# A change to a kernel

A Trainium2 kernel in Tile. Each change is traced through the code before it is run; then its result is given, and at the end why.

## The inputs

From the reference program:

~~~python
kernel_name = 'mk_perceiver_d2_seqx_r2_9d626f'
~~~

The reference program's inputs, by name, type and shape:

~~~text
x: float32 [8, 64, 512]
ctx_1024: float32 [8, 1601, 512]
mask_BxS2_bk0: bool [8, 1601]
L0_xattn_wq: float32 [512, 512]
L0_xattn_bq: float32 [512]
L0_xattn_wk: float32 [512, 512]
L0_xattn_bk: float32 [512]
L0_xattn_wv: float32 [512, 512]
L0_xattn_bv: float32 [512]
L0_xattn_wo: float32 [512, 512]
L0_xattn_bo: float32 [512]
L0_attn_Wq: float32 [16, 32, 32]
L0_attn_Wp: float32 [512, 512]
L0_attn_bp: float32 [512]
L0_ffn_gate_w: float32 [64, 512]
L0_ffn_gate_bias: float32 [64]
L0_ffn_Wg: float32 [64, 352, 512]
L0_ffn_Wu: float32 [64, 352, 512]
L0_ffn_Wd: float32 [64, 512, 352]
L0_ffn_Sg: float32 [704, 512]
L0_ffn_Su: float32 [704, 512]
L0_ffn_Sd: float32 [512, 704]
L1_xattn_Wq: float32 [512, 512]
L1_xattn_bq: float32 [512]
L1_xattn_Wkv: float32 [512, 1024]
L1_xattn_bkv: float32 [1024]
L1_xattn_Wo: float32 [512, 512]
L1_xattn_bo: float32 [512]
L1_attn_Wq: float32 [512, 512]
L1_attn_Wk: float32 [512, 512]
L1_attn_Wv: float32 [512, 512]
L1_attn_Wo: float32 [512, 512]
L1_attn_bo: float32 [512]
L1_ffn_rhs: float32 [512, 512]
~~~

## The kernel

This version passes the check below. Parts that the changes do not touch are left out, as marked.

~~~python
import math
from contextlib import ExitStack
import concourse.bass as bass
import concourse.tile as tile
from concourse import bass_isa, mybir
from concourse.masks import make_identity
from concourse._compat import with_exitstack
F32 = mybir.dt.float32
F32R = mybir.dt.float32r
BF16 = mybir.dt.bfloat16
F16 = mybir.dt.float16
I32 = mybir.dt.int32
U8 = mybir.dt.uint8
AF = mybir.ActivationFunctionType
ALU = mybir.AluOpType
AX = mybir.AxisListType
P = 128
B, S, D = 8, 64, 512
S2 = 1601
KEYS = 1608
H, HD = 16, 32
NT = B * S // P
NC = D // P
E, I = 64, 352
I_CHUNKS = ((0, 128), (128, 128), (256, 96))
NG, GS, TOPK_GROUP, TOPK = 8, 8, 4, 8
MAX_DOUBLES = B * S * TOPK // (P + 1)
MAX_SINGLES = E
UNITS = MAX_DOUBLES + MAX_SINGLES
TILES = 2 * MAX_DOUBLES + MAX_SINGLES
DOUBLES = (12, 14, 18, MAX_DOUBLES)
SINGLES = (40, 48, MAX_SINGLES)
ROUTED_SCALE = 2.5
NEG = -1.0e30
MAGIC = 12582912.0
LN_EPS = 1e-5
INV_SQRT_HD = 1.0 / math.sqrt(HD)
KEY_CHUNKS = tuple((k, 256) for k in range(0, 1280, 256)) + ((1280, KEYS - 1280),)
KEY_TILES = tuple((k, min(P, KEYS - k)) for k in range(0, KEYS, P))
SCORE_CHUNK = KEYS // 4
CHUNKS = [(b, i) for b in range(B) for i in range(len(KEY_CHUNKS))]
EARLY = 12
FILLED = 50
NKT = len(KEY_TILES)
# ... lines 45 to 75 left out
):
    nc = tc.nc
    def sbuf(name, bufs, side=None):
        return tc.tile_pool(name=name, bufs=bufs, side=side, reuse_waits="tile")
# ... lines 80 to 82 left out
    dram = ctx.enter_context(tc.tile_pool(name="dram", bufs=1, space=bass.MemoryType.DRAM))
    ps = ctx.enter_context(tc.tile_pool(name="ps", bufs=4, space=bass.MemoryType.PSUM))
    ps2 = ctx.enter_context(tc.tile_pool(name="ps2", bufs=2, space=bass.MemoryType.PSUM))
    def bank(name, shape=(P, 512)):
        return ps.tile(list(shape), F32, tag="mm", name=name)
    def two_banks(name):
        return ps2.tile([P, 2, 512], F32, tag="half", name=name)
    turn = [0]
    def evacuate(dst, src):
        turn[0] ^= 1
        if turn[0]:
            nc.vector.tensor_copy(dst, src)
        else:
            nc.scalar.copy(dst, src)
    xs = [const.tile([P, D], F32, tag=f"x{t}", name=f"x{t}") for t in range(NT)]
    biasT = const.tile([P, 4, NC], F32, tag="biasT", name="biasT")
    ident = const.tile([P, P], F32, tag="ident", name="ident")
    make_identity(nc, ident)
    power = const.tile([P, NT], F32, tag="power", name="power")
    nc.gpsimd.memset(power, -0.5)
    causal = const.tile([P, S], F32, tag="causal", name="causal")
    upper = const.tile([P, S], F32, tag="upper", name="upper")
# ... lines 105 to 116 left out
    before = const.tile([P, NG, NG], F32, tag="before", name="before")
# ... lines 118 to 127 left out
    yT = const.tile([P, NC, NT * P], F32, tag="yT", name="yT")
    def attention_pools(stack, layer):
        wp = stack.enter_context(sbuf(f"weights{layer}", 3 if layer == 0 else 4))
        qp = stack.enter_context(sbuf(f"q{layer}", 1))
        q = qp.tile([P, NC, B, 2, S], F32, tag="qbd", name=f"qbd{layer}")
        nc.gpsimd.memset(q.rearrange("p c b h q -> p (c b h q)"), 0.0)
        return wp, q
    o_dram = dram.tile([TILES, P, D], F32, name="o_dram")
    def clear_slots(zeros):
        at = [*range(2 * DOUBLES[0], 2 * MAX_DOUBLES), *range(2 * MAX_DOUBLES + SINGLES[0], TILES)]
        while at:
            n = 1
            while n < min(8, len(at)) and at[n] == at[0] + n:
                n += 1
            nc.sync.dma_start(
                out=o_dram[at[0] : at[0] + n].rearrange("j p d -> p j d"),
                in_=zeros.unsqueeze(1).to_broadcast([P, n, D]),
            )
            del at[:n]
            yield
    def load_w(src, name):
        t = wpool.tile([P, NC, D], F32, tag="w", name=name)
        nc.sync.dma_start(out=t, in_=src.rearrange("(c p) n -> p c n", p=P))
        return t
    def load_row(i, name):
        t = brow.tile([P, D], F32, tag="brow", name=name)
        nc.sync.dma_start(out=t, in_=bias_r[i : i + 1, :].partition_broadcast(P))
        return t
    spare = [iter(())]
    def meanwhile(n):
        for _ in range(n):
            next(spare[0], None)
    def layernorm(name, row_pool=None, both=False):
        mv = small.tile([P, NT, 2], F32, tag="mv", name=f"mv_{name}")
        for t in range(NT):
            st = small.tile([P, nc.vector.BN_STATS_DIM], F32, tag="bnst", name=f"st_{name}{t}")
            nc.vector.bn_stats(st, xs[t])
            nc.vector.bn_aggr(mv[:, t, :], st)
        rstd = small.tile([P, NT], F32, tag="rstd", name=f"rstd_{name}")
        nc.gpsimd.tensor_scalar(rstd, mv[:, :, 1], LN_EPS, None, ALU.add)
        nc.gpsimd.tensor_tensor(rstd, rstd, power, ALU.pow)
        meanwhile(2)
# ... lines 170 to 172 left out
        for t in range(NT):
            y = ypool.tile(
                [P, D], F32, tag="y", name=f"y_{name}{t}", bufs=NT if row_pool else 2
            )
            nc.vector.tensor_scalar(
                y, xs[t], mv[:, t, 0:1], rstd[:, t : t + 1], ALU.subtract, ALU.mult
            )
            rows.append(y)
            if row_pool is None or both:
                pt = bank(f"yTp_{name}{t}", (P, NC, P))
                for c in range(NC):
# ... lines 184 to 186 left out
        stack.close()
        return rows
    def normalise(t, y, name):
        mv = small.tile([P, 2], F32, tag="mv1", name=f"mv_{name}{t}")
        st = small.tile([P, nc.vector.BN_STATS_DIM], F32, tag="bnst", name=f"st_{name}{t}")
        nc.vector.bn_stats(st, xs[t])
        nc.vector.bn_aggr(mv, st)
        rstd = small.tile([P, 1], F32, tag="rstd1", name=f"rstd_{name}{t}")
        nc.gpsimd.tensor_scalar(rstd, mv[:, 1:2], LN_EPS, None, ALU.add)
        nc.gpsimd.tensor_tensor(rstd, rstd, power[:, 0:1], ALU.pow)
        nc.vector.tensor_scalar(y, xs[t], mv[:, 0:1], rstd, ALU.subtract, ALU.mult)
    def put_q(psum, c, bias):
        for i in range(4):
            r = slice(32 * i, 32 * i + 32)
            dst = qbd[r, c, :, i % 2, :]
            src = psum[r, :].rearrange("p (b q) -> p b q", b=B)
            if bias is None:
                evacuate(dst, src)
            elif i % 2:
                nc.vector.tensor_scalar(dst, src, bias[r, c : c + 1], None, ALU.add)
            else:
                nc.scalar.activation(dst, src, AF.Identity, bias=bias[r, c : c + 1], scale=1.0)
    def project_T(w, srcT, c, name):
        p = bank(name)
        for k in range(NC):
            nc.tensor.matmul(
                p,
                lhsT=w[:, k, c * P : (c + 1) * P],
                rhs=srcT[:, k, :],
                start=(k == 0),
                stop=(k == NC - 1),
            )
        return p
    def project(w, srcT, t, name):
        p = bank(name)
        for k in range(NC):
            nc.tensor.matmul(
                p,
                lhsT=srcT[:, k, t * P : (t + 1) * P],
                rhs=w[:, k, :],
                start=(k == 0),
                stop=(k == NC - 1),
            )
        return p
    def add_bias_to_x(row):
        for t in range(NT):
            nc.gpsimd.tensor_tensor(xs[t], xs[t], row, ALU.add)
    k_dram = dram.tile([B, NC, P, KEYS], F32, name="k_dram")
    v_dram = dram.tile([B, KEYS, D], F32, name="v_dram")
    w_int_dram = dram.tile([D, D], BF16, name="w_int_dram")
    w_scale_dram = dram.tile([P, D], F32, name="w_scale_dram")
    def split(dst_hi, dst_lo, src, low_engine):
        nc.scalar.copy(dst_hi, src)
        low_engine.tensor_tensor(dst_lo, src, dst_hi, ALU.subtract)
    def key_value_projector(kv, order):
        w_parts = []
        for i in range(2):
            parts = [kv.tile([P, NC, D], F32R, tag=f"w{i}{h}", name=f"w1kv{i}{h}_{order[0][0]}", bufs=1) for h in "hl"]
            for k in range(NC):
                raw = kv.tile(
# ... lines 247 to 257 left out
        def stage_chunk(b, i):
            k0, n = KEY_CHUNKS[i]
            raw = kv.tile([P, NC, n], F32, tag="ctx", name=f"ctx{b}_{i}", bufs=1)
            nc.sync.dma_start(
                out=raw, in_=ctxT[b, :, k0 : k0 + n].rearrange("(c p) k -> p c k", p=P)
            )
            hi = kv.tile([P, NC, n], F32R, tag="ctxh", name=f"ctxh{b}_{i}")
            lo = kv.tile([P, NC, n], F32R, tag="ctxl", name=f"ctxl{b}_{i}")
            split(hi, lo, raw, nc.gpsimd)
            staged[b, i] = hi, lo
        def project_chunk(b, i):
            k0, n = KEY_CHUNKS[i]
            hi, lo = staged.pop((b, i))
            kst = kv.tile([P, NC, n], F32, tag="kst", name=f"kst{b}_{i}", bufs=1)
            for c in range(NC):
                p = bank(f"k{b}_{i}_{c}")
                cs = slice(c * P, c * P + P)
                for k in range(NC):
                    for m, (w, x_) in enumerate(((wk_hi, hi), (wk_hi, lo), (wk_lo, hi))):
                        nc.tensor.matmul(
                            p[:, 0:n],
                            lhsT=w[:, k, cs],
                            rhs=x_[:, k, :],
                            start=(k == 0 and m == 0),
                            stop=(k == NC - 1 and m == 2),
                        )
                nc.scalar.activation(
                    kst[:, c, :], p[:, 0:n], AF.Identity, bias=biasT[:, BT_BK1, c : c + 1], scale=1.0
                )
                yield
            nc.sync.dma_start(
                out=k_dram[b, :, :, k0 : k0 + n].rearrange("c p k -> p c k"), in_=kst
            )
            nt = (n + P - 1) // P
            vst = kv.tile([P, nt, D], F32, tag="vst", name=f"vst{b}_{i}", bufs=1)
            for j in range(nt):
# ... lines 294 to 296 left out
                for k in range(NC):
                    for m, (x_, w) in enumerate(((hi, wv_hi), (hi, wv_lo), (lo, wv_hi))):
                        nc.tensor.matmul(
                            p[0:rows, :],
                            lhsT=x_[:, k, o : o + rows],
                            rhs=w[:, k, :],
                            start=(k == 0 and m == 0),
                            stop=(k == NC - 1 and m == 2),
                        )
                    if k == 1:
                        yield
                nc.vector.tensor_copy(vst[0:rows, j, :], p[0:rows, :])
                if j < nt - 1:
                    yield
            full = n // P
            nc.sync.dma_start(
# ... lines 313 to 315 left out
            if full < nt:
                nc.sync.dma_start(
                    out=v_dram[b, k0 + full * P : k0 + n, :], in_=vst[0 : n - full * P, full, :]
                )
            yield
        def project_all():
            stage_chunk(*order[0])
            for n, at in enumerate(order):
                for piece, _ in enumerate(project_chunk(*at)):
                    if piece == 1 and n + 1 < len(order):
                        stage_chunk(*order[n + 1])
                    yield
        return project_all()
    def short_weights(pool, q, kT, b0, scale, masked, name, bufs=2):
        sc = two_banks(f"sc_{name}")
        for par in range(2):
            r = slice(64 * par, 64 * par + 64)
            for c in range(NC):
                for b2 in range(2):
                    b = b0 + b2
                    o = c * P + b2 * S
                    nc.tensor.matmul(
                        sc[:, par, o : o + S],
                        lhsT=q[r, c, b, :, :].rearrange("p h q -> p (h q)"),
                        rhs=kT[r, c, b * S : (b + 1) * S],
                        start=True,
                        stop=True,
                    )
        src = sc.rearrange("p a (g k) -> p (a g) k", k=S)
        pr = pool.tile([P, 16, S], F32, tag="pr", name=f"pr_{name}", bufs=bufs)
        if masked:
            nc.vector.tensor_tensor(
                pr, src, causal.unsqueeze(1).to_broadcast([P, 16, S]), ALU.add
            )
            src = pr
        mx = small.tile([P, 16], F32, tag="mx", name=f"mx_{name}")
        nc.vector.tensor_reduce(mx, src, AX.X, ALU.max)
        nc.vector.tensor_tensor(pr, src, mx.unsqueeze(2).to_broadcast([P, 16, S]), ALU.subtract)
        nc.scalar.activation(pr, pr, AF.Exp, scale=scale)
        sm = small.tile([P, 16], F32, tag="sm", name=f"sm_{name}")
        nc.vector.tensor_reduce(sm, pr, AX.X, ALU.add)
        nc.vector.reciprocal(sm, sm)
        nc.vector.tensor_tensor(pr, pr, sm.unsqueeze(2).to_broadcast([P, 16, S]), ALU.mult)
        return pr
    def short_output(pool, pr, v, w_out, t, name, bufs=2):
        prT = pool.tile([P, 2, NC, P], F32, tag="prT", name=f"prT_{name}", bufs=bufs)
        for par in range(2):
            pt = bank(f"prTp_{name}{par}", (P, NC, P))
            for c in range(NC):
                g = 8 * par + 2 * c
                nc.tensor.transpose(
                    pt[:, c, :], pr[:, g : g + 2, :].rearrange("p g k -> p (g k)"), ident
                )
            evacuate(prT[:, par, :, :], pt)
        yield
        po = two_banks(f"po_{name}")
        for b2 in range(2):
            r = slice(64 * b2, 64 * b2 + 64)
            for c in range(NC):
                for i in range(4):
                    par, hh = i // 2, i % 2
                    h0 = c * P + 32 * i
                    nc.tensor.matmul(
                        po[32 * i : 32 * i + 32, b2, c * S : (c + 1) * S],
                        lhsT=v[r, h0 : h0 + 32],
                        rhs=prT[r, par, c, hh * S : (hh + 1) * S],
                        start=True,
                        stop=True,
                    )
        oT = pool.tile([P, NC, P], F32, tag="oT", name=f"oT_{name}", bufs=bufs)
        for b2 in range(2):
            evacuate(
                oT[:, :, b2 * S : (b2 + 1) * S],
                po[:, b2, 0 : NC * S].rearrange("p (c q) -> p c q", c=NC),
            )
        yield
        pp = project(w_out, oT, 0, f"pp_{name}")
        nc.vector.tensor_tensor(xs[t], pp, xs[t], ALU.add)
        yield
    def short_attention(pool, kT, vs, scale, masked, w_out, name):
        def weights_of(t):
            return short_weights(pool, qbd, kT, 2 * t, scale, masked, f"{name}{t}")
        after = weights_of(0)
        meanwhile(2)
        for t in range(NT):
            pr = after
            if t + 1 < NT:
                after = weights_of(t + 1)
                meanwhile(2)
            for _ in short_output(pool, pr, vs[t], w_out, t, f"{name}{t}"):
                meanwhile(1)
            next(clearing, None)
    early_kv = ExitStack()
    kv = early_kv.enter_context(sbuf("kv0", 2, "right"))
    zeros = kv.tile([P, D], F32, tag="zeros", name="zeros", bufs=1)
    nc.gpsimd.memset(zeros, 0.0)
    clearing = clear_slots(zeros)
    with ExitStack() as stack:
        wpool, qbd = attention_pools(stack, 0)
        pool = stack.enter_context(sbuf("att0", 1))
        w_k = wpool.tile([P, NC, D], F32, tag="w", name="w0k")
        cT = pool.tile([P, NC, B * S], F32, tag="cT", name="cT")
# ... lines 418 to 428 left out
        kT = pool.tile([P, NC, B * S], F32, tag="kT", name="kT0")
# ... lines 430 to 439 left out
        for c in range(NC):
            nc.scalar.activation(
                kT[:, c, :], kp[c], AF.Identity, bias=biasT[:, BT_BK0, c : c + 1], scale=1.0
            )
        vs = []
        for t in range(NT):
            p = project(w_v, cT, t, f"v0p{t}")
            v = pool.tile([P, D], F32, tag="v", name=f"v0_{t}", bufs=NT)
# ... lines 448 to 454 left out
        add_bias_to_x(bo)
        short_attention(pool, kT, vs, INV_SQRT_HD, True, w_o, "x0")
        w_q = wpool.tile([P, NC, P], F32, tag="bd", name="a0q", bufs=1)
        nc.gpsimd.memset(w_q.rearrange("p c n -> p (c n)"), 0.0)
# ... lines 459 to 466 left out
        kT = pool.tile([P, NC, B * S], F32, tag="kT", name="kT1")
        for c in range(NC):
            p = bank(f"q1p{c}")
            nc.tensor.matmul(p, lhsT=w_q[:, c, :], rhs=yT[:, c, :], start=True, stop=True)
            nc.scalar.copy(kT[:, c, :], p)
            put_q(p, c, None)
        vs = []
        for t in range(NT):
            p = bank(f"v1p{t}")
            for c in range(NC):
                nc.tensor.matmul(
                    p[:, c * P : (c + 1) * P],
                    lhsT=yT[:, c, t * P : (t + 1) * P],
                    rhs=w_q[:, c, :],
                    start=True,
                    stop=True,
                )
            v = pool.tile([P, D], F32, tag="v", name=f"v1_{t}", bufs=NT)
            evacuate(v, p)
            vs.append(v)
        add_bias_to_x(bo)
        short_attention(pool, kT, vs, math.sqrt(HD), False, w_o, "a0")
    late_kv = ExitStack()
    with ExitStack() as stack:
        found = stack.enter_context(sbuf("found", 1))
        AHEAD = 3
# ... lines 493 to 496 left out
        gate = rt.tile([P, NC, E], F32, tag="gate", name="gate", bufs=1)
        nc.sync.dma_start(out=gate, in_=gate_wT.rearrange("(c p) e -> p c e", p=P))
        gbias = rt.tile([P, E], F32, tag="gbias", name="gbias", bufs=1)
        nc.sync.dma_start(out=gbias, in_=gate_bias.partition_broadcast(P))
        rows = layernorm("n2", rt, True)
        y_dram = dram.tile([NT * P, D], F32, name="y_dram")
        for t in range(NT):
            nc.sync.dma_start(out=y_dram[t * P : (t + 1) * P, :], in_=rows[t])
        iota_r = rt.tile([P, P], F32, tag="iota_r", name="iota_r", bufs=1)
        nc.gpsimd.iota(
            iota_r, [[1, P]], base=0, channel_multiplier=0, allow_small_or_imprecise_dtypes=True
        )
        iota_h = rt.tile([P, P], F16, tag="iota_h", name="iota_h", bufs=1)
        nc.vector.tensor_copy(iota_h, iota_r)
        token = rt.tile([P, NT], F32, tag="token", name="token", bufs=1)
        nc.gpsimd.iota(
            token, [[P, NT]], base=0, channel_multiplier=1, allow_small_or_imprecise_dtypes=True
        )
        ones = rt.tile([P, P], F32, tag="ones", name="ones", bufs=1)
        nc.gpsimd.memset(ones, 1.0)
        earlier = rt.tile([P, P], F32, tag="earlier", name="earlier", bufs=1)
# ... lines 518 to 528 left out
        for t in range(NT):
# ... lines 530 to 538 left out
            scores = rt.tile([P, E], F32, tag="scores", name=f"scores{t}")
            nc.scalar.activation(scores, pl[:, 0:E], AF.Sigmoid)
            choice = rt.tile([P, NG, GS], F32, tag="choice", name=f"choice{t}")
            choice_f = choice.rearrange("p g j -> p (g j)")
            nc.vector.tensor_tensor(choice_f, scores, gbias, ALU.add)
            top = rt.tile([P, NG, 8], F32, tag="top", name=f"top{t}")
            for g in range(NG):
                nc.vector.max(top[:, g, :], choice[:, g, :])
            gsum = rt.tile([P, NG], F32, tag="gsum", name=f"gsum{t}")
# ... lines 548 to 550 left out
            better = rt.tile([P, NG, NG], F32, tag="better", name=f"better{t}")
            equal = rt.tile([P, NG, NG], F32, tag="equal", name=f"equal{t}")
# ... lines 553 to 556 left out
            gmask = rt.tile([P, NG], F32, tag="gmask", name=f"gmask{t}")
            nc.vector.tensor_reduce(gmask, better, AX.X, ALU.add)
            nc.vector.tensor_scalar(gmask, gmask, float(TOPK_GROUP), None, ALU.is_lt)
            nc.vector.tensor_tensor(
                choice, choice, gmask.unsqueeze(2).to_broadcast([P, NG, GS]), ALU.mult
            )
            nc.vector.tensor_scalar(choice_f, choice_f, 0.0, None, ALU.add)
            best = rt.tile([P, 8], F32, tag="best", name=f"best{t}")
            nc.vector.max(best, choice_f)
            rest = rt.tile([P, E], F32, tag="rest", name=f"rest{t}")
# ... lines 567 to 569 left out
            sel = rt.tile([P, E], F32, tag="sel", name=f"sel{t}", bufs=NT)
            nc.vector.tensor_tensor(sel, rest, choice_f, ALU.not_equal)
            rw = rt.tile([P, E], F32, tag="rw", name=f"rw{t}", bufs=NT)
            nc.vector.tensor_tensor(rw, sel, scores, ALU.mult)
            den = rt.tile([P, 1], F32, tag="den", name=f"den{t}")
            nc.vector.tensor_reduce(den, rw, AX.X, ALU.add)
            nc.vector.tensor_scalar(den, den, 1e-20, None, ALU.add)
            nc.vector.reciprocal(den, den)
            nc.vector.tensor_scalar(rw, rw, den, ROUTED_SCALE, ALU.mult, ALU.mult)
# ... lines 579 to 586 left out
        begun = rt.tile([E, NT], F32, tag="begun", name="begun")
        for i in range(NT):
            nc.vector.tensor_scalar(
                begun[:, i : i + 1], pc[0:E, 0:1], float(P * i), None, ALU.is_gt
            )
        n_units = rt.tile([E, 2], F32, tag="n_units", name="n_units")
        nc.vector.tensor_tensor(n_units[:, 0:1], begun[:, 1:2], begun[:, 3:4], ALU.add)
        odd = rt.tile([E, 2], F32, tag="odd", name="odd")
# ... lines 595 to 597 left out
        nc.tensor.matmul(
            pe[0:E, 0:2], lhsT=earlier[0:E, 0:E], rhs=n_units, start=True, stop=False
        )
        nc.tensor.matmul(pe[0:E, 0:2], lhsT=ident[0:E, 0:E], rhs=n_units, start=False, stop=True)
        upto = rt.tile([E, 2], F32, tag="upto", name="upto")
        nc.vector.tensor_copy(upto, pe[0:E, 0:2])
        passed = rt.tile([E, UNITS + 2], F32, tag="passed", name="passed", bufs=1)
        for i, (u0, u1) in enumerate(((0, MAX_DOUBLES), (MAX_DOUBLES, UNITS))):
            nc.vector.tensor_scalar(
                passed[:, u0:u1], iota_r[0:E, 0 : u1 - u0], upto[:, i : i + 1], None, ALU.is_ge
            )
        nc.vector.tensor_copy(passed[:, UNITS:], n_units)
        pm = bank("meta")
        nc.tensor.matmul(
            pm[0:1, 0 : UNITS + 2], lhsT=ones[0:E, 0:1], rhs=passed, start=True, stop=True
        )
        meta = found.tile([1, UNITS + 2], I32, tag="meta", name="meta")
        nc.vector.tensor_scalar(meta[:, 0:UNITS], pm[0:1, 0:UNITS], float(E - 1), None, ALU.min)
        nc.vector.tensor_copy(meta[:, UNITS:], pm[0:1, UNITS : UNITS + 2])
        lead = rt.tile([E, 2, P], F32, tag="lead", name="lead")
        nc.vector.tensor_copy(lead, n_units.unsqueeze(2).to_broadcast([E, 2, P]))
        pb = bank("base")
        for i, (of, m) in enumerate(((0, earlier), (1, earlier), (0, ident))):
            nc.tensor.matmul(
                pb[:, i * E : (i + 1) * E],
                lhsT=lead[:, of, :],
                rhs=m[0:E, 0:E],
                start=True,
                stop=True,
            )
        base = rt.tile([P, 3, E], F32, tag="base", name="base", bufs=1)
        nc.vector.tensor_scalar(base[:, 0], pb[:, 0:E], float(2 * P), 1.0, ALU.mult, ALU.add)
        nc.vector.tensor_scalar(base[:, 1], pb[:, 2 * E : 3 * E], float(2 * P), None, ALU.mult)
        nc.vector.tensor_scalar(
            base[:, 2],
# ... lines 633 to 640 left out
        slot = found.tile([P, NT, TOPK], I32, tag="slot", name="slot")
        share = found.tile([P, NT, TOPK], F32, tag="share", name="share")
        keys = []
        ptab = bank("ptab")
        for t in range(NT):
            pp = bank(f"pos{t}")
            for i in range(t + 1):
                nc.tensor.matmul(
                    pp[:, 0:E],
                    lhsT=earlier if i == t else ones,
                    rhs=chosen[i],
                    start=(i == 0),
                    stop=(i == t),
                )
            key = rt.tile([P, E], F32, tag="key", name=f"key{t}", bufs=NT)
# ... lines 656 to 661 left out
            s8 = rt.tile([P, TOPK], F32, tag="s8", name=f"s8_{t}", bufs=NT)
            nc.vector.max(s8, key)
            keys.append((key, s8))
            nc.vector.tensor_scalar(slot[:, t, :], s8, 1.0, None, ALU.subtract)
            jr = rt.tile([P, 2, TOPK], I32, tag="jr", name=f"jr{t}")
            nc.vector.tensor_scalar(jr[:, 0, :], slot[:, t, :], 7, None, ALU.logical_shift_right)
            nc.vector.tensor_scalar(jr[:, 1, :], slot[:, t, :], P - 1, None, ALU.bitwise_and)
            jrf = rt.tile([P, 2, TOPK], F16, tag="jrf", name=f"jrf{t}")
            nc.vector.tensor_copy(jrf, jr)
            in_row = rt.tile([P, TOPK, P], F16, tag="in_row", name=f"in_row{t}")
# ... lines 672 to 677 left out
            in_tile = rt.tile([P, TOPK, TILES], F16, tag="in_tile", name=f"in_tile{t}")
# ... lines 679 to 693 left out
        table = found.tile([P, TILES], I32, tag="table", name="table")
        nc.vector.tensor_copy(table, ptab[:, 0:TILES])
        for t, (key, s8) in enumerate(keys):
            match = rt.tile([P, TOPK, E], F32, tag="match", name=f"match{t}")
# ... lines 698 to 707 left out
        for _ in clearing:
            pass
        for _ in spare[0]:
# ... lines 711 to 715 left out
        def load_expert(e, name):
            at = bass.ds(e, 1)
            w = fetched.tile([P, 2 * NC * I + 2 * D], F32, tag="we", name=f"we{name}")
            nc.sync.dma_start(out=w, in_=we0[at].rearrange("o p n -> (o p) n"))
            w2 = fetched.tile([96, D], F32, tag="we2", name=f"we2{name}")
            nc.sync.dma_start(out=w2, in_=we1[at].rearrange("o p n -> (o p) n"))
            return w, w2
        def views(w, w2):
            n = NC * I
            g, u = (w[:, i * n : (i + 1) * n].rearrange("p (c n) -> p c n", c=NC) for i in range(2))
            return (g, u), (w[:, 2 * n : 2 * n + D], w[:, 2 * n + D :], w2)
        def fetch(unit):
            e = nc.sync.value_load(meta[0:1, unit : unit + 1], min_val=0, max_val=E - 1)
            raws[unit] = load_expert(e, f"_{unit}")
            for j in tiles_of(unit):
                xg = pool.tile([P, D], F32, tag="xg", name=f"xg{j}", bufs=AHEAD + 2)
                nc.gpsimd.indirect_dma_start(
                    out=xg,
                    out_offset=None,
                    in_=y_dram,
                    in_offset=bass.IndirectOffsetOnAxis(ap=table[:, j : j + 1], axis=0),
                )
                xgs[j] = xg
        def tiles_of(unit):
            if unit < MAX_DOUBLES:
                return 2 * unit, 2 * unit + 1
            return (unit + MAX_DOUBLES,)
        def split_weights(unit):
# ... lines 744 to 746 left out
            for h in "hl":
                w = pool.tile([P, n], F32R, tag=f"we_{h}", name=f"we_{h}{unit}")
                w2 = pool.tile([96, D], F32R, tag=f"we2_{h}", name=f"we2_{h}{unit}")
# ... lines 750 to 761 left out
        def turn_x(j):
            pt = bank(f"xTp{j}", (P, NC, P))
            x = xgs.pop(j)
            for c in range(NC):
                nc.tensor.transpose(pt[:, c, :], x[:, c * P : (c + 1) * P], ident)
            hi = pool.tile([P, NC, P], F32R, tag="xTh", name=f"xTh{j}")
            lo = pool.tile([P, NC, P], F32R, tag="xTl", name=f"xTl{j}")
            nc.scalar.copy(hi, pt)
            nc.vector.tensor_tensor(lo, pt, hi, ALU.subtract)
            xTs[j] = hi, lo
        def up(j, unit):
# ... lines 773 to 785 left out
            sg = pool.tile([P, I], F32, tag="sg", name=f"sg{j}")
            nc.scalar.activation(sg, gu[:, 0, 0:I], AF.Silu)
            h = pool.tile([P, I], F32, tag="h", name=f"h{j}")
            nc.vector.tensor_tensor(h, gu[:, 1, 0:I], sg, ALU.mult)
            hs[j] = h
        def turn_h(j):
            pt = bank(f"hTp{j}", (P, 3, P))
            for ic, (i0, n) in enumerate(I_CHUNKS):
                nc.tensor.transpose(pt[0:n, ic, :], hs[j][:, i0 : i0 + n], ident)
            hi = pool.tile([P, 3, P], F32R, tag="hTh", name=f"hTh{j}")
            lo = pool.tile([P, 3, P], F32R, tag="hTl", name=f"hTl{j}")
            for r, c in ((slice(0, P), slice(0, 2)), (slice(0, 96), slice(2, 3))):
                nc.scalar.copy(hi[r, c, :], pt[r, c, :])
                nc.vector.tensor_tensor(lo[r, c, :], pt[r, c, :], hi[r, c, :], ALU.subtract)
            hs[j] = hi, lo
        def down(j, unit):
# ... lines 802 to 813 left out
            o = pool.tile([P, D], F32, tag="o", name=f"o{j}", bufs=3)
            evacuate(o, po)
            nc.sync.dma_start(out=o_dram[j], in_=o)
        def work_on(units):
# ... lines 818 to 824 left out
            for n, (j, unit) in enumerate(tiles):
# ... lines 826 to 842 left out
                for _ in range(n_steps - n_steps // 2):
                    next(steps, None)
            down(*tiles[-1])
        counts = [
# ... lines 847 to 864 left out
        for part in range(4):
            cs = slice(P * part, P * part + P)
            w_f = pool.tile([P, NC, P], F32, tag="w_f", name=f"w_f{part}")
            nc.sync.dma_start(out=w_f, in_=rhs[:, cs].rearrange("(c p) n -> p c n", p=P))
            sc = pool.tile([P, 2, P], F32, tag="wsc", name=f"wsc{part}")
            nc.vector.tensor_reduce(
                sc[:, 1], w_f.rearrange("p c n -> p n c"), AX.X, ALU.max, apply_absolute_value=True
            )
            nc.gpsimd.partition_all_reduce(sc[:, 0], sc[:, 1], P, bass_isa.ReduceOp.max)
# ... lines 874 to 880 left out
            w8 = pool.tile([P, NC, P], BF16, tag="w8", name=f"w8_{part}")
# ... lines 882 to 886 left out
        def up_shared(i, hT):
            for ic, (i0, n) in enumerate(I_CHUNKS):
# ... lines 889 to 899 left out
                sg = pool.tile([P, NT * P], F32, tag="sgs", name=f"sgs{i}_{ic}")
                nc.scalar.activation(sg[0:n, :], pg[0:n, :], AF.Silu)
                nc.vector.tensor_tensor(hT[0:n, ic, :], pu[0:n, :], sg[0:n, :], ALU.mult)
        def down_shared(i, hT):
            for t in range(NT):
                for ic, (_, n) in enumerate(I_CHUNKS):
                    nc.tensor.matmul(
                        acc[t // 2][:, t % 2, :],
                        lhsT=hT[0:n, ic, t * P : (t + 1) * P],
                        rhs=shared[i][1][ic][0:n, :],
                        start=(i == 0 and ic == 0),
                        stop=(i == 1 and ic == 2),
                    )
        shared = [views(*load_expert(E + i, f"s{i}")) for i in range(2)]
        hTs = []
        for i in range(2):
            hTs.append(pool.tile([P, 3, NT * P], F32, tag="hTs", name=f"hTs{i}", bufs=1))
            up_shared(i, hTs[i])
            down_shared(i, hTs[i])
        for t in range(NT):
            for k in range(TOPK):
                og = pool.tile([P, D], F32, tag="og", name=f"og{t}_{k}", bufs=8)
                nc.gpsimd.indirect_dma_start(
                    out=og,
                    out_offset=None,
                    in_=o_dram.rearrange("j p d -> (j p) d"),
                    in_offset=bass.IndirectOffsetOnAxis(ap=slot[:, t, k : k + 1], axis=0),
# ... lines 927 to 932 left out
    with ExitStack() as stack:
        pool = stack.enter_context(sbuf("att1", 2))
        fold = pool.tile([P, 64], F32, tag="fold", name="fold", bufs=1)
        nc.vector.tensor_tensor(fold, ident[:, 0:64], ident[:, 64:P], ALU.add)
        q_hi, q_lo = [], []
        for i in range(2):
            h = pool.tile([P, 8, 2, S], F32R, tag=f"q_hi{i}", name=f"q_hi{i}", bufs=1)
            nc.gpsimd.memset(h.rearrange("p a h q -> p (a h q)").bitcast(F32), 0.0)
            l = pool.tile([P, NC, 2, S], F32R, tag=f"q_lo{i}", name=f"q_lo{i}", bufs=1)
# ... lines 942 to 944 left out
        qT = pool.tile([P, NC, B, S], F32, tag="qT", name="qT", bufs=1)
# ... lines 946 to 948 left out
        def split_queries(b):
# ... lines 950 to 959 left out
            m8 = pool.tile([P, KEYS], U8, tag="m8", name=f"m8_{b}", bufs=1)
            nc.sync.dma_start(out=m8, in_=mask[b : b + 1, :].partition_broadcast(P))
            mb = pool.tile([P, KEYS], BF16, tag="mb", name=f"mb_{b}")
# ... lines 963 to 965 left out
        def load_unit(b, c):
            kr = pool.tile([P, KEYS], F32, tag="kr", name=f"kr{b}_{c}", bufs=1)
            nc.sync.dma_start(out=kr, in_=k_dram[b, c])
            vr = pool.tile([P, NKT, 2, 64], F32, tag="vr", name=f"vr{b}_{c}", bufs=1)
# ... lines 970 to 980 left out
        def split_pair(b, pair):
            c, par = pair // 2, pair % 2
            kr, vr = raws[b, c]
            last = KEYS - (NKT - 1) * P
            k = pool.tile([P, KEYS], F32R, tag="ks", name=f"ks{b}_{pair}", bufs=3)
            own = slice(64 * par, 64 * par + 64)
            other = slice(64 - 64 * par, P - 64 * par)
            nc.scalar.copy(k[own], kr[own])
            low = nc.gpsimd if (b, pair) >= slots[FILLED] else nc.vector
            low.tensor_tensor(k[other], kr[own], k[own], ALU.subtract)
            v = pool.tile([P, NKT, 2, 64], F32R, tag="vs", name=f"vs{b}_{pair}", bufs=3)
            for r, j in ((slice(0, P), slice(0, NKT - 1)), (slice(0, last), slice(NKT - 1, NKT))):
                split(v[r, j, 0, :], v[r, j, 1, :], vr[r, j, par], nc.gpsimd)
            units[b, pair] = k, v
        def score(b, pair, half):
            c, par = pair // 2, pair % 2
            own = slice(64 * par, 64 * par + 64)
            k = units[b, pair][0]
            if half == 0:
                probs[b, pair] = (
                    pool.tile([P, KEYS], F32, tag="s", name=f"s{b}_{pair}"),
                    small.tile([P, 2], F32, tag="mx2", name=f"mx{b}_{pair}"),
                )
            s, mx = probs[b, pair]
            sc = two_banks(f"sc{b}_{pair}_{half}")
            h0 = 2 * half * SCORE_CHUNK
            for q in range(2):
                at = slice(h0 + q * SCORE_CHUNK, h0 + (q + 1) * SCORE_CHUNK)
                nc.tensor.matmul(
                    sc[:, q, 0:SCORE_CHUNK],
                    lhsT=q_hi[b % 2][:, pair].rearrange("p h q -> p (h q)"),
                    rhs=k[:, at],
                    start=True,
                    stop=False,
                )
                nc.tensor.matmul(
                    sc[:, q, 0:SCORE_CHUNK],
                    lhsT=q_lo[b % 2][own, c].rearrange("p h q -> p (h q)"),
                    rhs=k[own, at],
                    start=False,
                    stop=True,
                )
            at = slice(h0, h0 + 2 * SCORE_CHUNK)
            nc.vector.tensor_tensor_reduce(
                out=s[:, at].rearrange("p (a k) -> p a k", a=2),
                in0=sc[:, :, 0:SCORE_CHUNK],
                in1=masks[b][:, at].rearrange("p (a k) -> p a k", a=2),
                scale=1.0,
                scalar=-3.0e38,
                op0=ALU.add,
                op1=ALU.max,
                accum_out=mx[:, half : half + 1],
            )
        def exponentiate(b, pair):
            s, mx = probs[b, pair]
            nmx = small.tile([P, 1], F32, tag="nmx", name=f"nmx{b}_{pair}")
            nc.vector.tensor_scalar(nmx, mx[:, 0:1], mx[:, 1:2], -INV_SQRT_HD, ALU.max, ALU.mult)
            den = small.tile([P, 1], F32, tag="den2", name=f"den{b}_{pair}")
            nc.scalar.activation(s, s, AF.Exp, bias=nmx, scale=INV_SQRT_HD, accum_out=den)
            probs[b, pair] = s, den
        groups = [list(enumerate(KEY_TILES))[j0 : j0 + 4] for j0 in range(0, NKT, 4)]
        def turn_s(b, pair, g):
            group = groups[g]
            s = probs[b, pair][0]
            pt = bank(f"sTp{b}_{pair}_{g}", (P, 4, P))
            for j, (k0, n) in group:
                nc.tensor.transpose(pt[0:n, j % 4, :], s[:, k0 : k0 + n], ident)
            n, m = group[-1][1][1], len(group)
            sT = pool.tile([P, 4, 2, P], F32R, tag="sT", name=f"sT{b}_{pair}_{g}", bufs=3)
            split(sT[0:n, 0:m, 0, :], sT[0:n, 0:m, 1, :], pt[0:n, 0:m, :], nc.vector)
            turned[b, pair, g] = sT
        def weigh(b, pair, g):
            sT = turned.pop((b, pair, g))
            if g == 0:
                sums[b, pair] = bank(f"po{b}_{pair}")
            for j, (_, n) in groups[g]:
                nc.tensor.matmul(
                    sums[b, pair][:, 0 : 2 * P],
                    lhsT=units[b, pair][1][0:n, j].rearrange("p a d -> p (a d)"),
                    rhs=sT[0:n, j % 4].rearrange("p a q -> p (a q)"),
                    start=(j == 0),
                    stop=(j == NKT - 1),
                )
        def add_parts(b, pair):
            ot = pool.tile([P, 2, P], F32, tag="o", name=f"o{b}_{pair}")
            nc.scalar.copy(ot.rearrange("p a q -> p (a q)"), sums[b, pair][:, 0 : 2 * P])
            sums[b, pair] = sums[b, pair], ot
        def put_heads(b, pair):
            po, ot = sums.pop((b, pair))
            den = probs.pop((b, pair))[1]
            pq = po[:, 2 * P : 2 * P + 64]
            for i in range(2):
                nc.tensor.matmul(pq, lhsT=ot[:, i], rhs=fold, start=(i == 0), stop=(i == 1))
            nc.vector.reciprocal(den, den)
            for hh in range(2):
                r = slice(S * hh, S * hh + S)
                d0 = 64 * pair + HD * hh
                nc.vector.scalar_tensor_tensor(
                    heads[b][r, pair, :],
                    pq[r, HD * hh : HD * hh + HD],
                    den[r, :],
                    bv[r, d0 : d0 + HD],
                    ALU.mult,
                    ALU.add,
                )
            del units[b, pair]
        def merge_heads(b):
            if b % 2 == 0:
                oTs[b // 2] = pool.tile([P, 2, 2, P], F32, tag="oT1", name=f"oT1_{b}")
            oT = oTs[b // 2]
            pt = bank(f"oTp{b}", (P, 2, P))
            for g in range(2):
                nc.tensor.transpose(
                    pt[:, g, :],
                    heads[b][:, 4 * g : 4 * g + 4, :].rearrange("p a d -> p (a d)"),
                    ident,
                )
            q0 = (b % 2) * S
            for g in range(2):
                evacuate(
                    oT[:, g, :, q0 : q0 + S], pt[:, g, :].rearrange("p (h q) -> p h q", h=2)
                )
            if b % 2:
                t = b // 2
                pp = project(wo1, oT.rearrange("p g h q -> p (g h) q"), 0, f"pp1_{t}")
                nc.vector.tensor_tensor(xs[t], pp, xs[t], ALU.add)
        heads = {}
        oTs = {}
        pieces_of = [NC + 2 * ((n + P - 1) // P) for _, n in KEY_CHUNKS]
        done = sum(pieces_of[i] for _, i in CHUNKS[:EARLY])
        total = sum(pieces_of[i] for _, i in CHUNKS)
        n_finish = 7 + 17 * (NT - 1)
        last = ExitStack()
        final = {}
        def prepare_finish():
            fp = final["pool"] = last.enter_context(sbuf("finish", 1, "right"))
            for n, src in (("q", a1q), ("k", a1k), ("v", a1v), ("o", a1o)):
                w = final[n] = fp.tile([P, NC, D], F32, tag=f"w{n}", name=f"a1{n}")
                nc.sync.dma_start(out=w, in_=src.rearrange("(c p) n -> p c n", p=P))
            bo = load_row(BR_BO2, "bo2")
            for t in range(NT):
                final["bo", t] = bo
            yield
            qb = final["qbd"] = fp.tile([P, NC, 2, 2, S], F32, tag="qbd", name="qbd3")
            nc.gpsimd.memset(qb.rearrange("p c b h q -> p (c b h q)"), 0.0)
            w_int = final["w_int"] = fp.tile([P, NC, D], BF16, tag="w_int", name="w_int")
            nc.sync.dma_start(out=w_int, in_=w_int_dram.rearrange("(c p) n -> p c n", p=P))
            w_scale = final["w_scale"] = fp.tile([P, D], F32, tag="w_scale", name="w_scale")
            nc.sync.dma_start(out=w_scale, in_=w_scale_dram)
            for _ in range(6):
                yield
        def finish(t):
            fp, qb = final["pool"], final["qbd"]
            y = fp.tile([P, D], F32, tag="y", name=f"y4_{t}", bufs=2)
            normalise(t, y, "n4")
            yield
            yield
            pt = bank(f"y4T{t}", (P, NC, P))
            for c in range(NC):
                nc.tensor.transpose(pt[:, c, :], y[:, c * P : (c + 1) * P], ident)
            y4T = fp.tile([P, NC, P], F32, tag="y4T", name=f"y4T{t}")
            evacuate(y4T, pt)
            yield
            def transposed(w, name):
                p = bank(name, (P, NC, P))
                for c in range(NC):
                    for k in range(NC):
                        nc.tensor.matmul(
                            p[:, c, :],
                            lhsT=w[:, k, c * P : (c + 1) * P],
                            rhs=y4T[:, k, :],
                            start=(k == 0),
                            stop=(k == NC - 1),
                        )
                return p
            p = transposed(final["q"], f"q3p{t}")
            for i in range(4):
                r = slice(32 * i, 32 * i + 32)
                evacuate(qb[r, :, :, i % 2, :], p[r].rearrange("p c (b q) -> p c b q", b=2))
            yield
            kT = fp.tile([P, NC, P], F32, tag="kT", name=f"kT3_{t}")
            evacuate(kT, transposed(final["k"], f"k3p{t}"))
            yield
            v = fp.tile([P, D], F32, tag="v", name=f"v3_{t}")
            evacuate(v, project(final["v"], y4T, 0, f"v3p{t}"))
            nc.gpsimd.tensor_tensor(xs[t], xs[t], final["bo", t], ALU.add)
            yield
            pr = short_weights(fp, qb, kT, 0, INV_SQRT_HD, True, f"a1{t}", 1)
            yield
            yield
            yield
            yield from short_output(fp, pr, v, final["o"], t, f"a1{t}", 1)
            y = fp.tile([P, D], F32, tag="y", name=f"y5_{t}", bufs=2)
            normalise(t, y, "n5")
            scale = small.tile([P, 1], F32, tag="yscale", name=f"yscale{t}")
            nc.vector.tensor_reduce(scale, y, AX.X, ALU.max, apply_absolute_value=True)
            nc.vector.tensor_scalar(scale, scale, 1e-12, 1.0 / 127.0, ALU.max, ALU.mult)
            inv = small.tile([P, 1], F32, tag="yinv", name=f"yinv{t}")
            nc.vector.reciprocal(inv, scale)
            nc.vector.tensor_scalar(y, y, inv, 127.0, ALU.mult, ALU.min)
            nc.vector.tensor_scalar(y, y, -127.0, MAGIC, ALU.max, ALU.add)
            nc.vector.tensor_scalar(y, y, MAGIC, None, ALU.subtract)
            yield
            yield
            pt = bank(f"qTp{t}", (P, NC, P))
            for c in range(NC):
                nc.tensor.transpose(pt[:, c, :], y[:, c * P : (c + 1) * P], ident)
            q8 = fp.tile([P, NC, P], BF16, tag="q8", name=f"q8_{t}")
            nc.scalar.copy(q8, pt)
            yield
            pp = project(final["w_int"], q8, 0, f"pf{t}")
            nc.vector.scalar_tensor_tensor(y, pp, scale, final["w_scale"], ALU.mult, ALU.mult)
            nc.vector.tensor_tensor(y, y, xs[t], ALU.add)
            nc.sync.dma_start(out=out[t * P : (t + 1) * P, :], in_=y)
            yield
        def all_pieces():
            yield from pieces
            late_kv.close()
            yield from prepare_finish()
            for t in range(NT - 1):
                yield from finish(t)
        stream = all_pieces()
        def fill(n):
            nonlocal done
            for _ in range(n):
                next(stream, None)
                done += 1
        layernorm("n3")
        with sbuf("wq1", 1) as qpool:
            for half in range(2):
                w_q = qpool.tile([P, NC, 2 * P], F32, tag="wq", name=f"w1q{half}")
                cs = slice(half * 2 * P, (half + 1) * 2 * P)
                nc.sync.dma_start(out=w_q, in_=w1q[:, cs].rearrange("(c p) n -> p c n", p=P))
                for c in range(2):
                    nc.scalar.activation(
# ... lines 1216 to 1218 left out
                        bias=biasT[:, BT_BQ1, 2 * half + c : 2 * half + c + 1],
                        scale=1.0,
                    )
        bo = load_row(BR_BO1, "bo1")
# ... lines 1223 to 1225 left out
        probs, turned, sums = {}, {}, {}
        slots = [(b, pair) for b in range(B) for pair in range(8)]
        fill(20)
        n_early = done
        def ahead(n):
            if n < len(slots):
                b, pair = slots[n]
                if pair == 0:
                    split_queries(b)
                if pair % 2 == 0:
                    load_unit(b, pair // 2)
        ahead(0)
        split_pair(*slots[0])
        ahead(1)
        split_pair(*slots[1])
        ahead(2)
        for half in range(2):
            score(*slots[0], half)
        exponentiate(*slots[0])
        for n, now in enumerate(slots):
            b, pair = now
            if pair == 0:
                heads[b] = pool.tile([P, 8, HD], F32, tag="heads", name=f"heads{b}")
            if n < FILLED:
                goal = n_early + (n + 1) * (total - n_early) // FILLED
            else:
                goal = total + (n + 1 - FILLED) * n_finish // (len(slots) - 1 - FILLED)
            n_fill = goal - done
            def part(i):
                fill(n_fill * (i + 1) // 6 - n_fill * i // 6)
            after = slots[n + 1] if n + 1 < len(slots) else None
            if after:
                score(*after, 0)
            part(0)
            if after:
                score(*after, 1)
                exponentiate(*after)
            turn_s(*now, 0)
            part(1)
            turn_s(*now, 1)
            weigh(*now, 0)
            if n + 2 < len(slots):
                split_pair(*slots[n + 2])
            ahead(n + 3)
            part(2)
            turn_s(*now, 2)
            turn_s(*now, 3)
            weigh(*now, 1)
            part(3)
            weigh(*now, 2)
            weigh(*now, 3)
            add_parts(*now)
            part(4)
            put_heads(*now)
            if pair == 7:
                merge_heads(b)
            part(5)
        for _ in finish(NT - 1):
            pass
        last.close()
def _laid_out(a):
    import numpy as np
    a = {k: np.asarray(v) for k, v in a.items()}
    f = np.ascontiguousarray
    z = {}
    z["x"] = f(a["x"].reshape(B * S, D))
    pad = KEYS - S2
    z["ctxT"] = np.pad(a["ctx_1024"].transpose(0, 2, 1), ((0, 0), (0, 0), (0, pad)))
    z["ctx0T"] = f(a["ctx_1024"][:, :S].transpose(2, 0, 1).reshape(D, B * S))
    z["mask"] = np.pad(a["mask_BxS2_bk0"], ((0, 0), (0, pad)), constant_values=True)
    cols = [a["L0_xattn_bq"], a["L0_xattn_bk"], a["L1_xattn_bq"], a["L1_xattn_bkv"][:D]]
    z["bias_t"] = f(np.stack([c.reshape(NC, P).T for c in cols], 1))
# ... lines 1298 to 1315 left out
    def up(w, shared):
        w = np.concatenate([w, shared.reshape(2, I, D)])
        return f(w.transpose(0, 2, 1).reshape(E + 2, NC, P, I).transpose(0, 2, 1, 3))
    wd = np.concatenate([a["L0_ffn_Wd"], a["L0_ffn_Sd"].reshape(D, 2, I).transpose(1, 0, 2)])
    wd = wd.transpose(0, 2, 1)
# ... lines 1321 to 1337 left out
    z["rhs"] = f(a["L1_ffn_rhs"])
    return z
def kernel(**inputs):
    import numpy as np
    import concourse.bacc as bacc
    from concourse.bass_utils import run_bass_kernel_spmd
    nc = bacc.Bacc("TRN2", target_bir_lowering=False, num_devices=1)
    arrays, args = {}, []
    for name, a in _laid_out(inputs).items():
        arrays[f"in_{name}"] = a
        dt = mybir.dt.from_np(a.dtype)
        args.append(nc.dram_tensor(f"in_{name}", a.shape, dt, kind="ExternalInput").ap())
    out = nc.dram_tensor("out_0", (B * S, D), F32, kind="ExternalOutput").ap()
    with tile.TileContext(nc) as tc:
        perceiver(tc, *args, out)
    r = run_bass_kernel_spmd(nc, [arrays], core_ids=[0])
    return np.asarray(r.results[0]["out_0"]).reshape(B, S, D)
~~~

## The check

Each version is built for the chip and then run in the instruction-level simulator with its race detector on. The run must end, and the outputs must be finite and agree with the reference within bounds. A version can fail by a data race, a semaphore race, a deadlock, NaN or inf, wrong values, a read of memory that it has not written, or a refusal by the build. The simulator fills memory that was never written with NaN and refuses most reads of bytes that still belong to an earlier tile. Tile gives a tile its slot at its first write; tiles of one tag take their slots in the order in which the code first writes them, while other ready work may be reordered; a deadlock over slots is found when the kernel is built.

## Change 1, to the kernel above

~~~diff
--- before.py
+++ after.py
@@ -348,13 +348,16 @@
                 pr, src, causal.unsqueeze(1).to_broadcast([P, 16, S]), ALU.add
             )
             src = pr
+            yield
         mx = small.tile([P, 16], F32, tag="mx", name=f"mx_{name}")
         nc.vector.tensor_reduce(mx, src, AX.X, ALU.max)
         nc.vector.tensor_tensor(pr, src, mx.unsqueeze(2).to_broadcast([P, 16, S]), ALU.subtract)
         nc.scalar.activation(pr, pr, AF.Exp, scale=scale)
+        yield
         sm = small.tile([P, 16], F32, tag="sm", name=f"sm_{name}")
         nc.vector.tensor_reduce(sm, pr, AX.X, ALU.add)
         nc.vector.reciprocal(sm, sm)
+        yield
         nc.vector.tensor_tensor(pr, pr, sm.unsqueeze(2).to_broadcast([P, 16, S]), ALU.mult)
         return pr
     def short_output(pool, pr, v, w_out, t, name, bufs=2):
@@ -394,7 +397,12 @@
         yield
     def short_attention(pool, kT, vs, scale, masked, w_out, name):
         def weights_of(t):
-            return short_weights(pool, qbd, kT, 2 * t, scale, masked, f"{name}{t}")
+            steps = short_weights(pool, qbd, kT, 2 * t, scale, masked, f"{name}{t}")
+            while True:
+                try:
+                    next(steps)
+                except StopIteration as end:
+                    return end.value
         after = weights_of(0)
         meanwhile(2)
         for t in range(NT):
@@ -1165,13 +1173,15 @@
             evacuate(v, project(final["v"], y4T, 0, f"v3p{t}"))
             nc.gpsimd.tensor_tensor(xs[t], xs[t], final["bo", t], ALU.add)
             yield
-            pr = short_weights(fp, qb, kT, 0, INV_SQRT_HD, True, f"a1{t}", 1)
-            yield
+            pr = yield from short_weights(
+                fp, qb, kT, 0, INV_SQRT_HD, True, f"a1{t}", 1
+            )
             yield
             yield
             yield from short_output(fp, pr, v, final["o"], t, f"a1{t}", 1)
             y = fp.tile([P, D], F32, tag="y", name=f"y5_{t}", bufs=2)
             normalise(t, y, "n5")
+            yield
             scale = small.tile([P, 1], F32, tag="yscale", name=f"yscale{t}")
             nc.vector.tensor_reduce(scale, y, AX.X, ALU.max, apply_absolute_value=True)
             nc.vector.tensor_scalar(scale, scale, 1e-12, 1.0 / 127.0, ALU.max, ALU.mult)
@@ -1242,6 +1252,7 @@
         for half in range(2):
             score(*slots[0], half)
         exponentiate(*slots[0])
+        turn_s(*slots[0], 0)
         for n, now in enumerate(slots):
             b, pair = now
             if pair == 0:
@@ -1253,33 +1264,37 @@
             n_fill = goal - done
             def part(i):
                 fill(n_fill * (i + 1) // 6 - n_fill * i // 6)
-            after = slots[n + 1] if n + 1 < len(slots) else None
+            before_, after = slots[n - 1] if n else None, slots[n + 1] if n + 1 < len(slots) else None
             if after:
                 score(*after, 0)
             part(0)
+            if before_:
+                put_heads(*before_)
+            turn_s(*now, 1)
             if after:
                 score(*after, 1)
                 exponentiate(*after)
-            turn_s(*now, 0)
             part(1)
-            turn_s(*now, 1)
             weigh(*now, 0)
             if n + 2 < len(slots):
                 split_pair(*slots[n + 2])
             ahead(n + 3)
+            if before_ and pair == 0:
+                merge_heads(b - 1)
+            turn_s(*now, 2)
             part(2)
-            turn_s(*now, 2)
+            weigh(*now, 1)
             turn_s(*now, 3)
-            weigh(*now, 1)
             part(3)
             weigh(*now, 2)
+            if after:
+                turn_s(*after, 0)
+            part(4)
             weigh(*now, 3)
             add_parts(*now)
-            part(4)
-            put_heads(*now)
-            if pair == 7:
-                merge_heads(b)
             part(5)
+        put_heads(*slots[-1])
+        merge_heads(B - 1)
         for _ in finish(NT - 1):
             pass
         last.close()
~~~

### Trace

1. The diff, hunk by hunk.
 - `short_weights` gains three `yield`s: one inside `if masked:`, one after the Exp, one after the reciprocal. It touches `sc` (ps2, tag half, 2 bufs), `pr`, and `mx` and `sm` in `small`.
 - `weights_of` drives that generator to its end and returns `end.value`.
 - `finish` replaces a call plus three `yield`s by `yield from short_weights` plus two `yield`s, and adds one `yield` after `normalise(t, y, "n5")`.
 - Before the slot loop, `turn_s(*slots[0], 0)` is added (bank tag mm, `sT` bufs=3).
 - In the slot loop, `put_heads` moves to the next trip after `part(0)`. `merge_heads(b - 1)` moves to the next batch's first trip. `turn_s(after, 0)` moves to the end of the trip before, and the other turns and weighs are shifted.
 - After the loop, `put_heads(*slots[-1])` and `merge_heads(B - 1)` are added.
 - `n_finish`, `goal` and `part` keep their text.

2. Does `short_weights` still hand back `pr` to both callers? A generator's `return pr` becomes `StopIteration.value`. `return end.value` takes it in `short_attention`, and `pr = yield from` takes it in `finish`. Those are the only two callers printed. In the unmasked call `yield` runs twice, which the `while True` loop handles. Closed.

3. Is the double bank `sc` held over a yield? In `finish` masked is True. `nc.vector.tensor_tensor(pr, src, causal...)` is its only reader, and `src = pr` precedes the first yield. So `score` calls run between the pieces find both halves of tag half free to rotate. `mx` is made after the first yield and last read before the Exp. `sm` crosses one yield, and no printed code run in between makes a tile of tag `sm`. `pr` (fp, bufs=1) has no other claimant until the next `finish`. Closed.

4. `sT`, bufs=3, by hand. Trip 0 begins with sT(0,0). `turn_s(now,1)` makes two; `weigh(now,0)` leaves one; `turn_s(now,2)` makes two; `weigh(now,1)`, `turn_s(now,3)` leave groups 2 and 3; `weigh(now,2)` leaves one; `turn_s(after,0)` makes two; `weigh(now,3)` leaves sT(1,0). Every later trip repeats this, and trip 63 has no `after`. The peak is 2. Each `turned.pop` finds its key.

5. `s` and `den`. `turn_s(*after, 0)` reads `s` of `after`, which `exponentiate(*after)` filled earlier in the same trip. For slot 0 the exponentiate stands just before the new line. Two `s` tiles are live (now, after), and s(before) was last read by turn 3 one trip earlier. For den2: at the start of trip n, den(before) and den(now) are live, and `put_heads(*before_)` pops and reads den(before) before `exponentiate(*after)` makes a third. Two are live at most, as in the old order. This closes without the size of `small`.

6. PSUM banks, tag mm, 4 bufs. po(n) now lives until after `part(0)` of trip n+1. po(n+1) is first written in `weigh(*now, 0)`, after `put_heads(*before_)`, so only one po lives at a time. The V part of `project_chunk` yields after `k == 1` with its bank open, which is a second. A `pt` from a turn, or `oTp`/`pp` from `merge_heads` (one after the other), is a third. Three of four, so no slot cycle. The tile `o` (2 bufs) is written at the end of trip n and read in trip n+1, before the next is written.

7. `heads`. heads[b] is made at pair 0, and its first write is `put_heads` of (b,0) in trip 8b+1. `merge_heads(b - 1)` in trip 8b comes after `put_heads((b-1,7))` in the same trip. So all eight pairs are written before the transposes read. For b=7 the lines after the loop do both, and `xs[3]` is complete before `finish(NT - 1)`. `xs[2]` is complete in trip 48, and pieces of `finish` start only from trip 50. Closed.

8. K and V data: is any `load_unit` now ahead of its pieces? `ahead(n + 3)` still follows `part(1)`, and the counts per part are unchanged. `vs` and `ks`, bufs=3: trip n holds n, n+1, n+2; n-1 was last weighed one trip earlier. Closed.

9. Added yields cost pieces: does the budget still drain the stream? `fill` does one `next(stream, None)` per count, and `done` follows `goal`. First `total`: `pieces_of` is 4 + 2·2 = 8 for the five 256-key chunks and 4 + 2·3 = 10 for the 328-key one, 50 per batch, total 400. EARLY = 12 gives `done` = 100. `project_chunk` yields 4 times for K, then per j once at `k == 1` and once at its end: 8 and 10, in agreement. Trip 49: goal = n_early + 50·(400 − n_early)//50 = 400.

10. The pieces after 400. `prepare_finish` yields 1 + 6 = 7. Old `finish`: 2 after n4, 1 y4T, 1 q, 1 kT, 1 v, 3, then 3 of `short_output`, 2 before `qTp`, 1 after q8, 1 last = 16. The constant says 17, so it carried one spare per tile: 7 + 48 = 55 against 7 + 51 = 58. That resolves the disagreement.

11. New `finish`: 6 up to v, 3 inside `short_weights`, 2 after, 3 of `short_output` (14), 1 new after n5 (15), 2 before `qTp` (17), 1 after q8 (18), 1 last (19). Three tiles need 57, and with 7 that is 64 yields, so the last needed piece is number 464.

12. What does the loop deliver? `goal = total + (n + 1 - FILLED) * n_finish // (len(slots) - 1 - FILLED)`, n_finish = 58, divisor 13. n=50: 400 + 4 = 404. n=56: 400 + 406//13 = 431. n=63: 400 + 812//13 = 462. `part(0)` to `part(5)` sum exactly to `n_fill`, so `done` ends at 462, two short of 464.

13. Where does the stream stand at 462? 462 − 400 − 7 − 38 = 17 yields into `finish(2)`. It is suspended at the second yield before `pt = bank(f"qTp{t}"...)`. Not emitted: the transposes, `q8`, the `w_int` projection, and `nc.sync.dma_start(out=out[t * P : (t + 1) * P, :], in_=y)` for t=2.

14. Is the rest drained later? After the loop come `put_heads`, `merge_heads`, `for _ in finish(NT - 1): pass` and `last.close()`. That loop runs a fresh generator for t=3 only, and nothing printed calls `next(stream)` again. `all_pieces` covers t = 0, 1, 2 only. The creation of `pieces` is in left-out lines, but `done`, `total` and `pieces_of` are written to match it one for one.

15. Effect: rows 256 to 383 of `out` (batches 4 and 5) are never written. No instruction reads them, so no on-chip read of unwritten memory occurs. The abandoned y5_2 has no later accessor, so it blocks no slot. The DRAM output keeps its fill, which is NaN in this simulator. If the output buffer began as zeros it would be wrong values instead.

16. Weighing. Slots, banks and the reordered heads close. The certain fault on every schedule is the piece budget: 64 needed, 62 given, so the third tile's output store is never built. The build and run should end normally, and the output should then show NaN in 128 rows. Wrong finite values are the second possibility.

Verdict before the run: it produces NaN or inf (chance of passing: 4 in 100).

### Result

The version produced NaN or inf.

~~~text
output 0 (8, 64, 512): relative error nan (under 2e-2 is asked for); farthest at (4, 0, 0): nan for 0.6668293476104736; 65536 of 262144 elements are not finite
~~~

## Trying a fix

Steps 11 to 14 found this: `finish` now needs 19 pieces, but `n_finish` still says 17. The 65536 non-finite elements are the 128 rows of 512 that `finish(2)` never stores; (4, 0, 0) is the first of them, row 256.

~~~diff
--- before.py
+++ after.py
@@ -1118,5 +1118,5 @@
         done = sum(pieces_of[i] for _, i in CHUNKS[:EARLY])
         total = sum(pieces_of[i] for _, i in CHUNKS)
-        n_finish = 7 + 17 * (NT - 1)
+        n_finish = 7 + 19 * (NT - 1)
         last = ExitStack()
         final = {}
~~~

`n_finish` becomes 7 + 57 = 64. Trip 62 reaches 400 + 13·64//13 = 464, the piece that emits the last store, before `finish(NT - 1)` starts. Pieces in trips 50 to 62 come slightly earlier, but `xs[2]` is complete in trip 48. The remaining risk is tile slots or a value fault in the previously unbuilt tail of `finish(2)`; it repeats what tiles 0 and 1 already ran, so it weighs little. Chance of passing: 94 in 100.

The patched version passed the check.

The pass confirms that a budget of 64 suffices and that the moved turns and heads hold under this check; the patched version was not run on a chip. It cures the fault and gives up no part of the change. The forecast's "Pieces in trips 50 to 62 come slightly earlier" is false for trip 50: both budgets give 404. Draining `stream` before `finish(NT - 1)` would be another place for the cure.

## Why change 1 failed

The rule comes from the code: a generator emits its instructions only as far as it is advanced, and no printed line drains the remainder of `stream`. Before the change the last goal of 462 exceeded the 455 pieces needed. A chip would be harmed too, since the failing program contains no store for those rows; what those rows would hold on a chip was not measured.

The trace in hindsight. Steps 9 to 14 decided it; step 10 explained why the passing kernel held. Step 14 rested partly on the unseen creation of `pieces`, and step 15 on the output's initial fill; the failing run's NaN at (4, 0, 0) and its count of non-finite elements, exactly one tile's worth, fit both, and the patched run's pass bears out the piece count. Steps 4 to 8, on the moved turns and `put_heads`, named no second fault, and the patched version passes with that order kept.

To carry over. When yields are added to a generator advanced by a counted budget, recount its yields against the constant and the last integer-divided goal, and check whether anything drains the remainder before the results are needed.
